# Graph attention layer and mean-aggregation layer with layer normalisation and residuals

A Trainium2 kernel in raw Bass, and a series of changes to it. Each change is traced through the code, then its result is given.

The kernel runs five blocks in turn on 4096 nodes (NT = 32, NB = 4, NB1 = 8, R = 32 attention rounds). The first block normalises `x`, transposes the adjacency mask into `maskT` and writes its diagonal; the second splits per-head values into BF16/FP16 `parts`, stores them in `vals`, and multiplies weights into `fused`. The third block forms masked attention in PSUM and joins each round on gpsimd, and the last two compute the aggregation layer. One large buffer, `region`, serves in turn as `XH`, `mt`, `x1` with `at`, and `m1b`. Within a block, semaphore counts order the engines and the DMAs; a barrier of the five engines closes each block, and DMA transfers are ordered by waits on semaphores that DMAs raise.

## The inputs

The reference program's inputs, by name, type and shape:

~~~text
x: float32 [4096, 512]
adj: int32 [4096, 4096]
L0_gnn_W: float32 [512, 512]
L0_gnn_a_src: float32 [8, 64]
L0_gnn_a_dst: float32 [8, 64]
L1_gnn_W_self: float32 [512, 512]
L1_gnn_b_self: float32 [512]
L1_gnn_W_nb: float32 [512, 512]
L1_gnn_b_nb: float32 [512]
L1_gnn_W_comb: float32 [1024, 512]
L1_gnn_b_comb: float32 [512]
~~~

## The kernel

This version passes the check below. Parts that the changes do not touch are left out, as marked.

~~~python
import concourse.bass as bass
from concourse import mybir
from contextlib import ExitStack
F32 = mybir.dt.float32
BF16 = mybir.dt.bfloat16
FP16 = mybir.dt.float16
I32 = mybir.dt.int32
ALU = mybir.AluOpType
ACT = mybir.ActivationFunctionType
AX = mybir.AxisListType
RMAX = bass.bass_isa.ReduceOp.max
P = 128
F = 512
FC = F // P
H = 8
D = F // H
DE = D + 1
PP, PM = 3, 2
VP, VALW = PP * DE, (PP + PM) * DE
GSCALE = 2.0 ** 4
MSCALE = 2.0 ** 8
SLOPE = 0.2
EPS = 1e-5
BIG = float(2 ** 60)
IB = 1024
KB = IB // P
IB1 = 512
G = 2
LG = 4
RS, RM = 8, 4
BANKS = 8
def build(nc, x, adj, W, a_src, a_dst, W_self, b_self, W_nb, b_nb, W_comb, b_comb, out):
    N = x.shape[0]
    NT = N // P
    NB = N // IB
    NB1 = N // IB1
    NG = NT // G
    NL = NT // LG
    JQ = N // 4
    TQ = JQ // P
    TI = IB1 // P
    CB = TQ * TI * P // 1024
    def dram(name, shape, dt):
        return nc.dram_tensor(name, shape, dt, kind="Internal").ap()
# ... lines 45 to 51 left out
    with whole:
        def sem(name):
            return whole.enter_context(nc.semaphore(name))
        def sb(ctx, name, shape, dt):
            return ctx.enter_context(nc.sbuf_tensor(name, shape, dt))
        PS = whole.enter_context(nc.psum_tensor("PS", [P, BANKS, 512], F32))
        def bank16(b, dt):
            return PS[:, b, :].bitcast(dt)
# ... lines 60 to 65 left out
        c_i = sb(whole, "c_i", [P, H, NT], F32)
        bias_j = sb(whole, "bias_j", [P, NB, H, NT], F32)
        region = sb(whole, "region", [P, NT * F], F32)
        XH = region[:].rearrange("p (t f) -> p t f", t=NT)
        mt = region[:].bitcast(BF16).rearrange("p (t i) -> p t i", t=NT)
        x1 = region[:, 0:2 * KB * F].rearrange("p (e k f) -> p e k f", e=2, k=KB)
        at = region[:, 2 * KB * F:].rearrange("p (e h k d) -> p e h k d", e=2, h=H, k=KB)
        m1b = region[:, 2 * KB * F:].bitcast(BF16).rearrange("p (t i) -> p t i", t=NT)
        fused = sb(whole, "fused", [P, 2 * FC + 1, F], F32)
        dg_bf = dg_0 = fused[:, 0:NT * P // (2 * F), :].bitcast(BF16).rearrange("p k (t c) -> p (k t) c", c=P)
        dg_in = fused[:, FC:FC + NT * P // (2 * F), :].bitcast(I32).rearrange("p k (t c) -> p (k t) c", c=P)
        with ExitStack() as ctx:
            Wl = sb(ctx, "Wl", [P, FC, F], F32)
            WT = sb(ctx, "WT", [P, FC, F], F32)
            Wa = sb(ctx, "Wa", [P, FC, 2 * H], F32)
            a_blk = sb(ctx, "a_blk", [P, FC, 2 * H], F32)
            rstd = sb(ctx, "rstd", [P, NT], F32)
# ... lines 83 to 86 left out
            adj_in = sb(ctx, "adj_in", [P, 2, TI, JQ], I32)
            mask = sb(ctx, "mask", [P, 2, TI, JQ], BF16)
            stage = sb(ctx, "stage", [P, 2, TQ, IB1], BF16)
            half1, half2, half3 = (sb(ctx, f"half{i}", [P, TI, JQ >> i], BF16) for i in (1, 2, 3))
            h0 = sb(ctx, "h0", [P, 2, F], F32)
            h0T = sb(ctx, "h0T", [P, 2, FC, P], F32)
            degq = sb(ctx, "degq", [P, NT, 4], F32)
            dg_T = sb(ctx, "dg_T", [P, NT, P], BF16)
            XP = 4
            x_in = [sem(f"x_in{i}") for i in range(XP)]
            w_in, a_in, ident_set, a_cleared, w_ps, w_copied, stats_done, var_ready, sd_ready, norm_ready = (
                sem(n) for n in ("w_in", "a_in", "ident_set", "a_cleared", "w_ps", "w_copied", "stats_done", "var_ready",
                                 "sd_ready", "norm_ready"))
            adj_ld = [sem(f"adj_ld{i}") for i in range(2)]
            stage_out = [sem(f"stage_out{i}") for i in range(2)]
            mask_ready, trans_done, stage_ready, h0_ready, h0T_ps, h0T_ready, h_ps, h_copied, ds_copied, halved, deg_done = (
                sem(n) for n in ("mask_ready", "trans_done", "stage_ready", "h0_ready", "h0T_ps", "h0T_ready", "h_ps",
                                 "h_copied", "ds_copied", "halved", "deg_done"))
            dg_ld, dg_cast, dg_ps, dg_copied, dg_out = (sem(n) for n in ("dg_ld", "dg_cast", "dg_ps", "dg_copied", "dg_out"))
            B_H0T, B_H, B_DS = 4, 5, 6
            def row(a, n):
                return a[:, bass.ds(n, 1), :].rearrange("p o f -> p (o f)")
            def diagonal(a, first, tiles):
                return bass.AP(tensor=a.tensor, offset=first * (P * N + P), ap=[[N, P], [P * N + P, tiles], [1, P]])
            with nc.Block() as block:
                @block.sync
                def _(sp):
                    sp.dma_start(Wl[:], W.rearrange("(c p) f -> p c f", p=P)).then_inc(w_in, 16)
                    n = NT // XP
                    for i in range(XP):
                        sp.dma_start(XH[:, i * n:(i + 1) * n, :],
                                     x[i * n * P:(i + 1) * n * P, :].rearrange("(t p) f -> p t f", p=P)).then_inc(x_in[i], 16)
                    for half in range(2):
                        sp.wait_ge(dg_cast, half)
                        sp.dma_start(dg_in, diagonal(adj, half * (NT // 2), NT // 2)).then_inc(dg_ld, 16)
                    with sp.Fori(0, NB1) as b:
                        for q in range(4):
                            sp.wait_ge(mask_ready, b * 4 + q + 1)
                            sp.dma_start(adj_in[:, q % 2],
                                         adj[bass.ds(b * IB1, IB1), q * JQ:(q + 1) * JQ].rearrange("(t p) c -> p t c", p=P)
                                         ).then_inc(adj_ld[q % 2], 16)
                @block.gpsimd
                def _(pool):
                    nc.gpsimd.memset(a_blk[:], 0.0).then_inc(a_cleared, 1)
                    nc.gpsimd.memset(identf[:], 0.0).then_inc(ident_set, 1)
                    nc.gpsimd.memset(identb[:], 0.0).then_inc(ident_set, 1)
                    pool.wait_ge(ident_set, 2)
                    for m in (identf, identb):
                        nc.gpsimd.affine_select(out=m[:], in_=m[:], compare_op=ALU.not_equal, fill=1.0, base=0,
                                                pattern=[[-1, P]], channel_multiplier=1).then_inc(ident_set, 1)
                    pool.wait_ge(dg_copied, 2)
                    pool.dma_start(diag_raw, dg_T[:]).then_inc(dg_out, 16)
                    for i in range(2):
                        pool.wait_ge(stage_out[i], 16 * 2 * NB1 + 16)
                    pool.dma_start(diagonal(maskT, 0, NT), dg_0).then_inc(dg_out, 16)
                @block.vector
                def _(dve):
                    dve.sem_inc(mask_ready, 2)
                    dve.sem_inc(h_copied, 1)
                    dve.sem_inc(ds_copied, 1)
                    dve.wait_ge(w_ps, 1)
                    nc.vector.tensor_copy(WT[:], PS[:, 0:FC, :]).then_inc(w_copied, 1)
# ... lines 149 to 155 left out
                    dve.wait_ge(stats_done, 2 * NT)
                    nc.vector.tensor_scalar(ve[:], mv[:, :, 1], EPS, None, ALU.add).then_inc(var_ready, 1)
                    step = [0]
                    def link(ins):
                        step[0] += 1
                        ins.then_inc(norm_ready, 1)
                        dve.wait_ge(norm_ready, step[0])
                    dve.wait_ge(sd_ready, 1)
                    link(nc.vector.reciprocal(rstd[:], sd[:]))
# ... lines 165 to 167 left out
                    link(nc.vector.tensor_tensor(rstd[:], rstd[:], tmp[:], ALU.mult))
                    link(nc.vector.scalar_tensor_tensor(out=nmr[:], in0=mv[:, :, 0], scalar=-1.0, in1=rstd[:],
                                                        op0=ALU.mult, op1=ALU.mult))
                    dve.wait_ge(w_ps, 2)
                    nc.vector.tensor_copy(Wa[:], PS[:, FC, 0:FC * 2 * H].rearrange("p (k h) -> p k h", k=FC)).then_inc(w_copied, 1)
                    for half in range(2):
                        dve.wait_ge(dg_ld, 16 * (half + 1))
                        o = half * (NT // 2)
                        nc.vector.tensor_scalar(dg_bf[:, o:o + NT // 2, :], dg_in, 0.0, None, ALU.is_gt).then_inc(dg_cast, 1)
                    dve.wait_ge(dg_ps, 1)
                    v = PS[:, 0:NT // 8, :].bitcast(BF16).rearrange("p b (t c) -> p (b t) c", c=P)
                    nc.vector.tensor_copy(dg_T[:], v).then_inc(dg_copied, 1)
                    dve.wait_ge(dg_copied, 1)
                    nc.vector.tensor_tensor(dg_0[:], dg_T[:], identb[:].unsqueeze(1).to_broadcast([P, NT, P]),
                                            ALU.max).then_inc(dg_copied, 1)
                    def cast(b, q, e):
                        dve.wait_ge(adj_ld[q % 2], (e + q // 2 + 1) * 16)
                        dve.wait_ge(trans_done, (b * 4 + q + 1) * CB)
                        nc.vector.tensor_scalar(mask[:, q % 2], adj_in[:, q % 2], 0.0, None, ALU.is_gt).then_inc(mask_ready, 1)
                    def degrees(b, q):
                        n = b * 4 + q
                        dve.wait_ge(mask_ready, n + 3)
                        src = mask[:, q % 2]
                        for i, dst in enumerate((half1, half2, half3)):
                            w = JQ >> (i + 1)
                            nc.vector.tensor_tensor(dst[:], src[:, :, 0:w], src[:, :, w:2 * w], ALU.add).then_inc(halved, 1)
                            dve.wait_ge(halved, n * 3 + i + 1)
                            src = dst
                        nc.vector.tensor_reduce(degq[:, bass.ds(b * TI, TI), q:q + 1].rearrange("p t o -> p (t o)"),
                                                half3[:], AX.X, ALU.add).then_inc(deg_done, 1)
                    def products_out(b, q):
                        n = b * 4 + q
                        dve.wait_ge(h_ps, n + 1)
                        nc.vector.tensor_scalar(row(XH, n), PS[:, B_H, :], 1.0, None, ALU.mult).then_inc(h_copied, 1)
                        nc.vector.tensor_copy(row(d_s, n), PS[:, B_DS, 0:2 * H]).then_inc(ds_copied, 1)
                    def quarters(b, last):
# ... lines 204 to 214 left out
                    dve.wait_ge(deg_done, 4 * NB1)
                    nc.vector.tensor_reduce(deg[:], degq[:], AX.X, ALU.add).then_inc(deg_done, 1)
                    dve.wait_ge(deg_done, 4 * NB1 + 1)
                    nc.vector.tensor_scalar(deg[:], deg[:], 1.0, GSCALE, ALU.max, ALU.mult).then_inc(deg_done, 1)
# ... lines 219 to 221 left out
                def _(act):
# ... lines 223 to 236 left out
                    with act.Fori(0, NB1) as b:
                        for q in range(4):
# ... lines 239 to 251 left out
                            act.dma_start(maskT[q * JQ:(q + 1) * JQ, bass.ds(b * IB1, IB1)].rearrange("(t p) c -> p t c", p=P),
                                          stage[:, q % 2]).then_inc(stage_out[q % 2], 16)
                @block.tensor
                def _(pe):
# ... lines 256 to 269 left out
                    pe.wait_ge(w_copied, 2)
                    pe.wait_ge(dg_cast, 2)
                    for t in range(NT):
                        last = nc.tensor.transpose(bank16(t // 8, BF16)[:, (t % 8) * P:(t % 8 + 1) * P], dg_bf[:, t, :], identb[:])
                    last.then_inc(dg_ps, 1)
                    pe.wait_ge(dg_copied, 1)
                    with pe.Fori(0, NB1) as b:
                        for q in range(4):
# ... lines 278 to 295 left out
                            for k in range(FC):
                                nc.tensor.matmul(PS[:, B_H, :], h0T[:, q % 2, k, :], WT[:, k, :], start=k == 0, stop=k == FC - 1)
                            for k in range(FC):
                                last = nc.tensor.matmul(PS[:, B_DS, 0:2 * H], h0T[:, q % 2, k, :], Wa[:, k, :],
                                                        start=k == 0, stop=k == FC - 1)
                            last.then_inc(h_ps, 1)
        with ExitStack() as ctx:
            bp = sb(ctx, "bp", [P, H, NT], F32)
            bm = sb(ctx, "bm", [P, H, NT], F32)
            dc = sb(ctx, "dc", [P, H, NT], F32)
            t_i = sb(ctx, "t_i", [P, H, NT], F32)
            lk = sb(ctx, "lk", [P, H, NT], F32)
            dmax = sb(ctx, "dmax", [P, H], F32)
# ... lines 309 to 311 left out
            Wp = sb(ctx, "Wp", [P, FC, F], F32)
            WpT = sb(ctx, "WpT", [P, FC, F], F32)
            Wc = sb(ctx, "Wc", [P, FC, F], F32)
            bcol = sb(ctx, "bcol", [P, 2 * FC], F32)
            bwide = sb(ctx, "bwide", [P, 2 * FC, P], F32)
            bc_row = sb(ctx, "bc_row", [P, F], F32)
            sb(ctx, "clear", [P, 256], F32)
            parts = sb(ctx, "parts", [P, 2, NT, VALW], BF16)
            dmax_ready, dall_ready, small, exp_done, sT_ps, sT_ready, s_out = (
                sem(n) for n in ("dmax_ready", "dall_ready", "small", "exp_done", "sT_ps", "sT_ready", "s_out"))
            val_ready, hi_ready, rest_ready, mid_ready, minus_ready, plus_ready = (
                sem(n) for n in ("val_ready", "hi_ready", "rest_ready", "mid_ready", "minus_ready", "plus_ready"))
            parts_out = [sem(f"parts_out{i}") for i in range(2)]
            b_in, wide, fused_ps, fused_copied = (sem(n) for n in ("b_in", "wide", "fused_ps", "fused_copied"))
            wp_in = [sem(f"wp_in{i}") for i in range(2)]
            wc_in = [sem(f"wc_in{i}") for i in range(2)]
            B_W, B_BIAS = 2, 7
# ... lines 329 to 331 left out
            def part(e, i):
                p = parts[:, e, :, i * DE:(i + 1) * DE]
                return p if i < PP else p.bitcast(FP16)
            with nc.Block() as block:
                @block.sync
                def _(sp):
                    for e in range(2):
                        sp.sem_inc(parts_out[e], 16)
                    sp.dma_start(Wp[:], W_self.rearrange("(c p) f -> p c f", p=P)).then_inc(wp_in[0], 16)
                    sp.dma_start(Wc[:], W_comb[0:F, :].rearrange("(c p) f -> p c f", p=P)).then_inc(wc_in[0], 16)
                    sp.wait_ge(sT_ready, 1)
                    for b in range(NB):
                        sp.dma_start(s_rows[b].rearrange("h (k p) -> k h p", p=P), s_T[b * KB:(b + 1) * KB]).then_inc(s_out, 16)
                    for h in range(H - 1):
                        if h == 1:
                            sp.wait_ge(fused_ps, 1)
                            sp.dma_start(Wp[:], W_nb.rearrange("(c p) f -> p c f", p=P)).then_inc(wp_in[1], 16)
                        if h == 3:
                            sp.wait_ge(fused_ps, 2)
                            sp.dma_start(Wc[:], W_comb[F:2 * F, :].rearrange("(c p) f -> p c f", p=P)).then_inc(wc_in[1], 16)
                        sp.wait_ge(minus_ready, h + 1)
                        sp.wait_ge(plus_ready, h + 3)
                        sp.dma_start(vals[h], parts[:, h % 2]).then_inc(parts_out[h % 2], 16)
                    sp.wait_ge(parts_out[0], 16 + 16 * (H // 2))
                    sp.wait_ge(parts_out[1], 16 * (H // 2))
                    sp.wait_ge(s_out, 16 * NB)
                @block.gpsimd
                def _(pool):
                    with nc.allow_non_contiguous_dma(reason="bias columns"):
                        pool.dma_start(bcol[:, 0:FC], b_self.rearrange("(c p) -> p c", p=P)).then_inc(b_in, 16)
                        pool.dma_start(bcol[:, FC:], b_nb.rearrange("(c p) -> p c", p=P)).then_inc(b_in, 16)
                    pool.dma_start(bc_row[:], b_comb.rearrange("(o f) -> o f", o=1).to_broadcast([P, F])).then_inc(b_in, 16)
                    pool.wait_ge(dmax_ready, 1)
                    nc.gpsimd.partition_all_reduce(dall[:], dmax[:], P, RMAX).then_inc(dall_ready, 1)
                    pool.wait_ge(b_in, 48)
                    nc.gpsimd.tensor_copy(bwide[:], bcol[:].unsqueeze(2).to_broadcast([P, 2 * FC, P])).then_inc(wide, 1)
                    pool.sem_inc(plus_ready, 2)
                    with pool.Fori(0, H // 2) as hp:
                        for e in range(2):
                            pool.wait_ge(mid_ready, hp * 2 + e + 1)
                            nc.gpsimd.tensor_tensor(part(e, 2), val[:, e, 0], part(e, 1), ALU.subtract).then_inc(plus_ready, 1)
                @block.tensor
                def _(pe):
                    for h in range(H):
                        last = nc.tensor.transpose(PS[0:NT, h // 4, (h % 4) * P:(h % 4 + 1) * P], d_s[:, :, H + h], identf[:])
                    last.then_inc(sT_ps, 1)
                    for i in range(2):
                        pe.wait_ge(wp_in[i], 16)
                        if i:
                            pe.wait_ge(fused_copied, 2)
                        for k in range(FC):
                            for c in range(FC):
                                last = nc.tensor.transpose(PS[:, B_W + k, c * P:(c + 1) * P], Wp[:, c, k * P:(k + 1) * P], identf[:])
                        last.then_inc(fused_ps, 1)
                        pe.wait_ge(wc_in[i], 16)
                        pe.wait_ge(wide, 1)
                        for c in range(FC):
                            nc.tensor.matmul(PS[:, B_BIAS, :], bwide[:, i * FC + c, :], Wc[:, c, :],
                                             start=i == 0 and c == 0, stop=i == 1 and c == FC - 1)
                        pe.wait_ge(fused_copied, 2 * i + 1)
                        for k in range(FC):
                            for c in range(FC):
                                last = nc.tensor.matmul(PS[:, B_W + k, :], WpT[:, c, k * P:(k + 1) * P], Wc[:, c, :],
                                                        start=c == 0, stop=c == FC - 1)
                        last.then_inc(fused_ps, 1)
                @block.vector
                def _(dve):
                    step = [0]
                    def link(ins):
                        step[0] += 1
                        ins.then_inc(small, 1)
                        dve.wait_ge(small, step[0])
                    nc.vector.tensor_reduce(dmax[:], d_v, AX.X, ALU.max).then_inc(dmax_ready, 1)
                    for b in range(NB):
# ... lines 406 to 419 left out
                    with dve.Fori(0, H // 2) as hp:
# ... lines 421 to 425 left out
                        def rest(e):
                            dve.wait_ge(hi_ready, hp * 4 + e * 2 + 1)
                            nc.vector.tensor_tensor(val[:, e, 0], val[:, e, 0], part(e, 0), ALU.subtract).then_inc(rest_ready, 1)
                        def minus_rest(e):
                            dve.wait_ge(hi_ready, hp * 4 + e * 2 + 2)
                            nc.vector.tensor_tensor(part(e, 4), val[:, e, 1], part(e, 3), ALU.subtract).then_inc(minus_ready, 1)
                        dve.wait_ge(plus_ready, hp * 2 + 1)
                        value(0, 0)
                        value(0, 1)
                        rest(0)
                        dve.wait_ge(plus_ready, hp * 2 + 2)
                        value(1, 0)
                        minus_rest(0)
# ... lines 439 to 441 left out
                    dve.wait_ge(fused_copied, 5)
                    nc.vector.tensor_tensor(fused[:, 2 * FC, :], fused[:, 2 * FC, :], bc_row[:], ALU.add).then_inc(wide, 1)
                @block.scalar
                def _(act):
                    def copied(dst, b0, banks, done):
                        act.wait_ge(fused_ps, done)
                        nc.scalar.activation(dst, PS[:, b0:b0 + banks, :], ACT.Copy).then_inc(fused_copied, 1)
# ... lines 449 to 454 left out
                    for hp in range(H // 2):
                        def hi(e, s):
                            act.wait_ge(val_ready, hp * 4 + e * 2 + s + 1)
                            nc.scalar.activation(part(e, s * PP), val[:, e, s], ACT.Copy).then_inc(hi_ready, 1)
                        def mid(e):
                            act.wait_ge(rest_ready, hp * 2 + e + 1)
                            nc.scalar.activation(part(e, 1), val[:, e, 0], ACT.Copy).then_inc(mid_ready, 1)
                        act.wait_ge(parts_out[0], (hp + 1) * 16)
                        hi(0, 0)
                        hi(0, 1)
                        mid(0)
                        act.wait_ge(parts_out[1], (hp + 1) * 16)
                        hi(1, 0)
                        hi(1, 1)
                        mid(1)
                        i = hp // 2
                        if hp == 1:
                            act.wait_ge(dg_out, 32)
                        if hp % 2 == 0:
                            copied(WpT[:], B_W, FC, 2 * i + 1)
                        else:
                            copied(fused[:, i * FC:(i + 1) * FC, :], B_W, FC, 2 * i + 2)
                    copied(fused[:, 2 * FC, :].unsqueeze(1), B_BIAS, 1, 4)
        m1_ld = [whole.enter_context(nc.semaphore(f"m1_ld{i}")) for i in range(2)]
        m1_dg = [whole.enter_context(nc.semaphore(f"m1_dg{i}")) for i in range(2)]
        def load_mask(sp, m1_, e, b, count):
            sp.dma_start(m1_[:], maskT[:, bass.ds(b * IB1, IB1)].rearrange("(t p) i -> p t i", p=P)).then_inc(m1_ld[e], 16)
            sp.wait_ge(m1_ld[e], count * 16)
            for ti in range(TI):
                sp.dma_start(m1_[:, bass.ds(b * TI + ti, 1), ti * P:(ti + 1) * P],
                             diag_raw[:, bass.ds(b * TI + ti, 1), :]).then_inc(m1_dg[e], 16)
        x_ld = [sem(f"x_ld{i}") for i in range(2)]
        at_ld = [sem(f"at_ld{i}") for i in range(2)]
        def load_x(sp, b, e):
            sp.dma_start(x1[:, e], x[bass.ds(b * IB, IB), :].rearrange("(k p) f -> p k f", p=P)).then_inc(x_ld[e], 16)
        def load_attention(sp, b, e):
            sp.dma_start(at[:, e].rearrange("p h k d -> p h (k d)"),
                         attn[bass.ds(b, 1)].rearrange("o h p c -> (o p) h c")).then_inc(at_ld[e], 16)
        R = NB * H
        with ExitStack() as ctx:
# ... lines 495 to 505 left out
            mt_ld = [sem(f"mt_ld{i}") for i in range(2)]
            vt_ld = [sem(f"vt_ld{i}") for i in range(2)]
            srow_ld, srow_used, step_ready, mp_ready, mm_ready, bank_done, acc_ready, acc_free, join, o_out, set_up = (
                sem(n) for n in ("srow_ld", "srow_used", "step_ready", "mp_ready", "mm_ready", "bank_done",
                                 "acc_ready", "acc_free", "join", "o_out", "set_up"))
            ROUND = NG * KB
            JOIN = 7
            bias_f = bias_j[:].rearrange("p b h t -> p (b h t)")
            with nc.Block() as block:
                @block.sync
                def _(sp):
                    def load_srow(b, h):
                        r = b * H + h
                        sp.wait_ge(srow_ld, (r + 1) * 16)
                        sp.wait_ge(srow_used, r + 1)
                        sp.dma_start(srow[:, bass.ds(r % 2, 1)].rearrange("p o i -> p (o i)"),
                                     s_rows[bass.ds(b, 1), bass.ds(h, 1)].rearrange("o q i -> (o q) i").to_broadcast([P, IB])
                                     ).then_inc(srow_ld, 16)
                    def load_groups(b, h, with_mask):
                        r = b * H + h
                        for l in range(NL):
                            js = slice(l * LG, (l + 1) * LG)
                            sp.wait_ge(bank_done, r * ROUND + (l + 1) * (LG // G) * KB)
                            sp.wait_ge(vt_ld[l % 2], (r * (NL // 2) + l // 2 + 1) * 16)
                            sp.dma_start(vt[:, js, :], vals[bass.ds(h, 1), :, js, :].rearrange("o p t c -> (o p) t c")
                                         ).then_inc(vt_ld[l % 2], 16)
                            if with_mask:
                                sp.wait_ge(mt_ld[l % 2], (b * (NL // 2) + l // 2 + 1) * 16)
                                sp.dma_start(mt[:, js, :], maskT[l * LG * P:(l + 1) * LG * P, bass.ds(b * IB, IB)]
                                             .rearrange("(t p) i -> p t i", p=P)).then_inc(mt_ld[l % 2], 16)
                    for ld in (srow_ld, *vt_ld, *mt_ld):
                        sp.sem_inc(ld, 16)
                    with sp.Fori(0, NB) as b:
                        load_srow(b, 0)
                        load_groups(b, 0, True)
                        sp.wait_ge(parts_out[1], 16 + 16 * (H // 2))
                        with sp.Fori(1, H) as h:
                            load_srow(b, h)
                            load_groups(b, h, False)
                    sp.wait_ge(mm_ready, R * NG)
                    load_x(sp, 0, 0)
                    load_attention(sp, 0, 0)
                @block.scalar
                def _(act):
                    act.sem_inc(srow_used, 2)
                    act.sem_inc(acc_ready, KB)
                    def steps(r, c):
                        for u in range(RS):
# ... lines 554 to 588 left out
                def _(dve):
                    dve.sem_inc(mp_ready, RS)
                    with dve.Fori(0, NB) as b:
                        with dve.Fori(0, H) as h:
                            with dve.Fori(0, NG // RS) as c:
                                def group(u):
                                    return (b * H + h) * NG + c * RS + u, mt[:, bass.ds(c * (RS * G) + u * G, G), :]
                                def plus(u):
                                    n, m_ = group(u)
                                    l = u * G // LG
                                    dve.wait_ge(step_ready, n + 1)
                                    dve.wait_ge(mt_ld[l % 2], (b * (NL // 2) + c * (RS * G // LG // 2) + l // 2 + 2) * 16)
                                    dve.wait_ge(bank_done, ROUND - (RM - 1) * KB + n * KB)
                                    nc.vector.tensor_tensor(mp[:, u % RM], stp[:, u], m_, ALU.min).then_inc(mp_ready, 1)
                                def minus(u):
                                    n, m_ = group(u)
                                    dve.wait_ge(mp_ready, n + RS + 1)
                                    nc.vector.tensor_tensor(mm[:, u % RM], m_, mp[:, u % RM], ALU.subtract).then_inc(mm_ready, 1)
                                for u in range(0, RS, 2):
                                    plus(u)
                                    plus(u + 1)
                                    minus(u)
                                    minus(u + 1)
                @block.tensor
                def _(pe):
                    pe.sem_inc(bank_done, ROUND)
                    def group(r, c, u, opens):
                        l = u * G // LG
                        pe.wait_ge(vt_ld[l % 2], (r * (NL // 2) + c * (RM * G // LG // 2) + l // 2 + 2) * 16)
                        pe.wait_ge(mm_ready, r * NG + c * RM + u + 1)
                        for k in range(KB):
                            if opens:
                                pe.wait_ge(acc_ready, r * KB + k + 1)
                            for j in range(G):
                                v = vt[:, bass.ds(c * (RM * G) + u * G + j, 1), :].rearrange("p o c -> p (o c)")
                                first = opens and j == 0
                                nc.tensor.matmul(PS[:, k, 0:VP], mp[:, u, j, k * P:(k + 1) * P], v[:, 0:VP],
                                                 start=first, stop=not first, skip_group_check=True)
                                last = nc.tensor.matmul(PS[:, k, VP:VALW], mm[:, u, j, k * P:(k + 1) * P], v[:, VP:VALW].bitcast(FP16),
                                                        start=False, stop=True, skip_group_check=True)
                            last.then_inc(bank_done, 1)
                    with pe.Fori(0, R) as r:
                        for u in range(RM):
                            group(r, 0, u, u == 0)
                        with pe.Fori(1, NG // RM) as c:
                            for u in range(RM):
                                group(r, c, u, False)
                @block.gpsimd
                def _(pool):
                    nc.gpsimd.memset(minus1[:], -1.0).then_inc(set_up, 1)
                    pool.wait_ge(set_up, 1)
                    pool.sem_inc(acc_free, 1)
                    with pool.Fori(0, NB) as b:
                        with pool.Fori(0, H) as h:
                            r = b * H + h
                            def step(n, ins, *also):
                                ins.then_inc(join, 1)
                                pool.wait_ge(join, r * JOIN + n)
                            def rows_of(c):
                                return c[:, bass.ds(h, 1), bass.ds(b * KB, KB)].rearrange("p o k -> p (o k)").unsqueeze(2) \
                                    .to_broadcast([P, KB, DE])
                            pool.wait_ge(acc_ready, (r + 2) * KB)
                            step(1, nc.gpsimd.tensor_tensor(whole_s[:], acc[:, :, 0:PP + 1:PP, :], acc[:, :, 1:PP + 2:PP, :], ALU.add))
                            step(2, nc.gpsimd.tensor_tensor(whole_s[:, :, 0, :], whole_s[:, :, 0, :], acc[:, :, 2, :], ALU.add))
                            pool.sem_inc(acc_free, 1)
                            step(3, nc.gpsimd.tensor_tensor(whole_s[:, :, 0, :], whole_s[:, :, 0, :], rows_of(a_i), ALU.mult))
                            step(4, nc.gpsimd.tensor_tensor(whole_s[:, :, 1, :], whole_s[:, :, 1, :], rows_of(c_i), ALU.mult))
                            step(5, nc.gpsimd.tensor_tensor(joined[:], whole_s[:, :, 0, :], whole_s[:, :, 1, :], ALU.add))
                            step(6, nc.gpsimd.tensor_tensor(rden[:], joined[:, :, D], minus1[:], ALU.pow))
                            pool.wait_ge(o_out, (r + 1) * 16)
                            step(7, nc.gpsimd.tensor_tensor(o_sb[:], joined[:, :, 0:D], rden[:].unsqueeze(2).to_broadcast([P, KB, D]),
                                                            ALU.mult))
        layer1 = ExitStack()
        gh = sb(layer1, "gh", [P, NT, F], FP16)
        gl = sb(layer1, "gl", [P, NT, F], FP16)
        m1a = sb(layer1, "m1a", [P, NT, IB1], BF16)
        with ExitStack() as ctx:
# ... lines 666 to 680 left out
            LN = 7
            PAIR = 2 * KB
            NPAIR = NB // 2
            with nc.Block() as block:
                @block.sync
                def _(sp):
                    def store(b, bp, e):
                        sp.wait_ge(x1_ready, (b + 1) * KB)
                        sp.dma_start(x1_self[bass.ds(b * KB, KB), :, 0, :].rearrange("k p f -> p k f"), x1[:, e]).then_inc(x1_out[e], 16)
                        for k in range(KB):
                            sp.wait_ge(self_ready, 2 + b * KB + k + 1)
                            sp.dma_start(x1_self[bass.ds(b * KB + k, 1), :, 1, :].rearrange("o p f -> (o p) f"),
                                         sf[:, k % 2]).then_inc(sf_out[k % 2], 16)
                        sp.wait_ge(x1_out[e], (bp + 2) * 16)
                    for e in range(2):
                        sp.sem_inc(x1_out[e], 16)
                        sp.sem_inc(sf_out[e], 16)
                    load_x(sp, 1, 1)
                    load_attention(sp, 1, 1)
                    load_mask(sp, m1a, 0, 0, 1)
                    with sp.Fori(0, NPAIR - 1) as bp:
                        for e in range(2):
                            store(bp * 2 + e, bp, e)
                            load_x(sp, bp * 2 + e + 2, e)
                            load_attention(sp, bp * 2 + e + 2, e)
                    for e in range(2):
                        store(NB - 2 + e, NPAIR - 1, e)
                    for e in range(2):
                        sp.wait_ge(sf_out[e], 16 * NT // 2 + 16)
                @block.vector
                def _(dve):
                    def residual(b, bp, e, k):
# ... lines 713 to 715 left out
                        nc.vector.tensor_tensor(x1[:, e, k].rearrange("p (h d) -> p h d", d=D),
                                                x1[:, e, k].rearrange("p (h d) -> p h d", d=D),
                                                at[:, e, :, k, :], ALU.add).then_inc(x1_ready, 1)
                        dve.wait_ge(x1_ready, b * KB + k + 1)
                        nc.vector.bn_stats(stats1[:, k], x1[:, e, k]).then_inc(st1, 1)
# ... lines 721 to 741 left out
                    def products_out(b, k):
                        t = b * KB + k
                        dve.wait_ge(both_ps, t + 3)
                        dve.wait_ge(sf_out[k % 2], (b * (KB // 2) + k // 2 + 1) * 16)
                        nc.vector.tensor_tensor(sf[:, k % 2], PS[:, 2 + k % 2, :], bias_row, ALU.add).then_inc(self_ready, 1)
                        dve.wait_ge(gh_ready, t + 1)
                        nc.vector.scalar_tensor_tensor(out=gl[:, bass.ds(t, 1)].rearrange("p o f -> p (o f)"), in0=PS[:, 4 + k % 2, :],
# ... lines 749 to 834 left out
                    for k in range(KB):
                        t = (NB - 1) * KB + k
                        if k < KB - 1:
                            transposes(t + 1, k + 1)
                        products(t, k)
        with ExitStack() as ctx:
            xs = sb(ctx, "xs", [P, 4, 2, F], F32)
            fin = sb(ctx, "fin", [P, 2, F], F32)
            xs_ld = [sem(f"xs_ld{i}") for i in range(TI)]
            fin_out = [sem(f"fin_out{i}") for i in range(2)]
            sum_ps, y_ready, fin_ready = (sem(n) for n in ("sum_ps", "y_ready", "fin_ready"))
            JL = 4
            with nc.Block() as block:
                @block.sync
                def _(sp):
                    load_mask(sp, m1b, 1, 1, 1)
                    with sp.Fori(0, NB1 // 2 - 1) as bp:
                        for e, m1_ in enumerate((m1a, m1b)):
                            sp.wait_ge(sum_ps, (bp * 2 + e + 1) * TI)
                            load_mask(sp, m1_, e, bp * 2 + 2 + e, bp + 2)
                @block.gpsimd
                def _(pool):
                    with pool.Fori(0, NB1) as b:
                        for ti in range(TI):
                            pool.wait_ge(fin_ready, b * TI + ti + 1)
                            pool.dma_start(xs[:, ti].rearrange("p s f -> p (s f)"),
                                           x1_self[bass.ds(b * TI + ti, 1)].rearrange("o p s f -> (o p) (s f)")).then_inc(xs_ld[ti], 16)
                @block.tensor
                def _(pe):
                    with pe.Fori(0, NB1 // 2) as bp:
                        for e, m1_ in enumerate((m1a, m1b)):
                            pe.wait_ge(m1_dg[e], (bp + 1) * 16 * TI)
                            for ti in range(TI):
                                pe.wait_ge(y_ready, (bp * 2 + e) * TI + ti + 1)
                                def tiles(j0, first, last_):
                                    for j in range(JL):
                                        for g_ in (gh, gl):
                                            ins = nc.tensor.matmul(
                                                PS[:, ti, :], m1_[:, bass.ds(j0 + j, 1), ti * P:(ti + 1) * P].rearrange("p o c -> p (o c)"),
                                                g_[:, bass.ds(j0 + j, 1), :].rearrange("p o c -> p (o c)"),
                                                start=first and j == 0 and g_ is gh, stop=last_ and j == JL - 1 and g_ is gl)
                                    return ins
                                tiles(0, True, False)
                                with pe.Fori(JL, NT - JL, JL) as j0:
                                    tiles(j0, False, False)
                                tiles(NT - JL, False, True).then_inc(sum_ps, 1)
                @block.vector
                def _(dve):
                    dve.sem_inc(fin_ready, TI)
                    dve.sem_inc(y_ready, TI)
                    with dve.Fori(0, NB1) as b:
                        for ti in range(TI):
                            t = b * TI + ti
                            dve.wait_ge(xs_ld[ti], (b + 1) * 16)
                            dve.wait_ge(fin_out[ti % 2], (b * (TI // 2) + ti // 2 + 1) * 16)
                            dve.wait_ge(sum_ps, t + 1)
                            nc.vector.scalar_tensor_tensor(out=fin[:, ti % 2], in0=PS[:, ti, :], scalar=rdeg[:, bass.ds(t, 1)],
                                                           in1=xs[:, ti, 1, :], op0=ALU.mult, op1=ALU.add).then_inc(y_ready, 1)
                            dve.wait_ge(y_ready, t + TI + 1)
                            nc.vector.scalar_tensor_tensor(out=fin[:, ti % 2], in0=fin[:, ti % 2], scalar=0.0, in1=xs[:, ti, 0, :],
                                                           op0=ALU.max, op1=ALU.add).then_inc(fin_ready, 1)
                @block.scalar
                def _(act):
                    for e in range(2):
                        act.sem_inc(fin_out[e], 16)
                    with act.Fori(0, NB1) as b:
                        for ti in range(TI):
                            t = b * TI + ti
                            act.wait_ge(fin_ready, t + TI + 1)
                            act.dma_start(out[bass.ds(t * P, P), :], fin[:, ti % 2]).then_inc(fin_out[ti % 2], 16)
                    for e in range(2):
                        act.wait_ge(fin_out[e], NT // 2 * 16 + 16)
        layer1.close()
_INS = ["x", "adj", "L0_gnn_W", "L0_gnn_a_src", "L0_gnn_a_dst", "L1_gnn_W_self", "L1_gnn_b_self",
        "L1_gnn_W_nb", "L1_gnn_b_nb", "L1_gnn_W_comb", "L1_gnn_b_comb"]
def kernel(**inputs):
# ... lines 911 to 916 left out
    for name in _INS:
        a = _np.ascontiguousarray(inputs[name])
        arrays[f"in_{name}_dram"] = a
        args.append(nc.dram_tensor(f"in_{name}_dram", a.shape, _mybir.dt.from_np(a.dtype), kind="ExternalInput").ap())
    out = nc.dram_tensor("out_0_dram", inputs["x"].shape, _mybir.dt.float32, kind="ExternalOutput").ap()
# ... lines 922 to 925 left out
~~~

## The check

Each version is built for the chip and then run in the instruction-level simulator with its race detector on. The run must end, and the outputs must be finite and agree with the reference within bounds. A version can fail by a data race (a PSUM bank conflict among them), a semaphore race, a deadlock, NaN or inf, wrong values, a read of memory that it has not written, or a refusal by the build. The simulator fills memory that was never written with NaN and refuses most reads of bytes that still belong to an earlier tile.

## Change 1, to the kernel above

~~~diff
--- before.py
+++ after.py
@@ -468,8 +468,6 @@
                         hi(1, 1)
                         mid(1)
                         i = hp // 2
-                        if hp == 1:
-                            act.wait_ge(dg_out, 32)
                         if hp % 2 == 0:
                             copied(WpT[:], B_W, FC, 2 * i + 1)
                         else:
~~~

This removes the scalar engine's wait for `dg_out` to reach 32, which stood before its first copy into `fused`. Two things are to be checked: whether the DMA that reads `dg_0` has completed before `copied` writes `fused[:, 0:FC]`, and whether the DMA writes to `diag_raw` and `maskT` have completed before the later loads read those tensors.

In the first block gpsimd issues the store that reads `dg_0` last, and the second block's two `bcol` loads and `bc_row` load follow on the same queue. The Trainium skill, "DMA: Bandwidth & Descriptors", states that a gpsimd-issued DMA posts +1 from all 16 engines, and that this write lands only after every earlier write of that engine. So `pool.wait_ge(b_in, 48)`, three loads of 16, passes only once both `dg_out` stores have landed. Behind it come the `bwide` copy, `wide` at 1, `pe.wait_ge(wide, 1)`, the matmuls that bring `fused_ps` to 2, and the copy into `fused[:, 0:FC]`, which awaits 2. The read of `dg_0` is over by then.

Sync reads `maskT` and `diag_raw` in `load_groups` and `load_mask`, in later blocks. Before them it passes `sp.wait_ge(plus_ready, h + 3)`. Every raise of `plus_ready` follows gpsimd's `b_in` wait in program order, and the `diag_raw` store precedes the `dg_0` store on that queue. Both tensors are complete before sync loads them.

Verdict: it passes the check.

Result: the version passed the check.

## Change 2, on top of change 1

~~~diff
--- before.py
+++ after.py
@@ -71,9 +71,6 @@
         x1 = region[:, 0:2 * KB * F].rearrange("p (e k f) -> p e k f", e=2, k=KB)
         at = region[:, 2 * KB * F:].rearrange("p (e h k d) -> p e h k d", e=2, h=H, k=KB)
         m1b = region[:, 2 * KB * F:].bitcast(BF16).rearrange("p (t i) -> p t i", t=NT)
-        fused = sb(whole, "fused", [P, 2 * FC + 1, F], F32)
-        dg_bf = dg_0 = fused[:, 0:NT * P // (2 * F), :].bitcast(BF16).rearrange("p k (t c) -> p (k t) c", c=P)
-        dg_in = fused[:, FC:FC + NT * P // (2 * F), :].bitcast(I32).rearrange("p k (t c) -> p (k t) c", c=P)
         with ExitStack() as ctx:
             Wl = sb(ctx, "Wl", [P, FC, F], F32)
             WT = sb(ctx, "WT", [P, FC, F], F32)
@@ -91,7 +88,10 @@
             h0 = sb(ctx, "h0", [P, 2, F], F32)
             h0T = sb(ctx, "h0T", [P, 2, FC, P], F32)
             degq = sb(ctx, "degq", [P, NT, 4], F32)
+            dg_in = sb(ctx, "dg_in", [P, NT // 2, P], I32)
+            dg_bf = sb(ctx, "dg_bf", [P, NT, P], BF16)
             dg_T = sb(ctx, "dg_T", [P, NT, P], BF16)
+            dg_0 = dg_bf
             XP = 4
             x_in = [sem(f"x_in{i}") for i in range(XP)]
             w_in, a_in, ident_set, a_cleared, w_ps, w_copied, stats_done, var_ready, sd_ready, norm_ready = (
@@ -118,7 +118,7 @@
                                      x[i * n * P:(i + 1) * n * P, :].rearrange("(t p) f -> p t f", p=P)).then_inc(x_in[i], 16)
                     for half in range(2):
                         sp.wait_ge(dg_cast, half)
-                        sp.dma_start(dg_in, diagonal(adj, half * (NT // 2), NT // 2)).then_inc(dg_ld, 16)
+                        sp.dma_start(dg_in[:], diagonal(adj, half * (NT // 2), NT // 2)).then_inc(dg_ld, 16)
                     with sp.Fori(0, NB1) as b:
                         for q in range(4):
                             sp.wait_ge(mask_ready, b * 4 + q + 1)
@@ -138,7 +138,8 @@
                     pool.dma_start(diag_raw, dg_T[:]).then_inc(dg_out, 16)
                     for i in range(2):
                         pool.wait_ge(stage_out[i], 16 * 2 * NB1 + 16)
-                    pool.dma_start(diagonal(maskT, 0, NT), dg_0).then_inc(dg_out, 16)
+                    pool.dma_start(diagonal(maskT, 0, NT), dg_0[:]).then_inc(dg_out, 16)
+                    pool.wait_ge(dg_out, 32)
                 @block.vector
                 def _(dve):
                     dve.sem_inc(mask_ready, 2)
@@ -173,7 +174,7 @@
                     for half in range(2):
                         dve.wait_ge(dg_ld, 16 * (half + 1))
                         o = half * (NT // 2)
-                        nc.vector.tensor_scalar(dg_bf[:, o:o + NT // 2, :], dg_in, 0.0, None, ALU.is_gt).then_inc(dg_cast, 1)
+                        nc.vector.tensor_scalar(dg_bf[:, o:o + NT // 2, :], dg_in[:], 0.0, None, ALU.is_gt).then_inc(dg_cast, 1)
                     dve.wait_ge(dg_ps, 1)
                     v = PS[:, 0:NT // 8, :].bitcast(BF16).rearrange("p b (t c) -> p (b t) c", c=P)
                     nc.vector.tensor_copy(dg_T[:], v).then_inc(dg_copied, 1)
@@ -299,6 +300,7 @@
                                 last = nc.tensor.matmul(PS[:, B_DS, 0:2 * H], h0T[:, q % 2, k, :], Wa[:, k, :],
                                                         start=k == 0, stop=k == FC - 1)
                             last.then_inc(h_ps, 1)
+        fused = sb(whole, "fused", [P, 2 * FC + 1, F], F32)
         with ExitStack() as ctx:
             bp = sb(ctx, "bp", [P, H, NT], F32)
             bm = sb(ctx, "bm", [P, H, NT], F32)
@@ -541,8 +543,9 @@
                             load_srow(b, h)
                             load_groups(b, h, False)
                     sp.wait_ge(mm_ready, R * NG)
-                    load_x(sp, 0, 0)
-                    load_attention(sp, 0, 0)
+                    for e in range(2):
+                        load_x(sp, e, e)
+                        load_attention(sp, e, e)
                 @block.scalar
                 def _(act):
                     act.sem_inc(srow_used, 2)
~~~

This gives `dg_in` and `dg_bf` buffers in the first scope, allocates `fused` after it, adds a gpsimd wait on `dg_out`, and loads both halves of `x1` and `at` at the attention block's end. Two things are to be checked: whether the DMAs reading `dg_T` and `dg_0` finish before their bytes are reused, and whether each load into `x1[:, 1]` and `at[:, 1]` is ordered against that half's readers.

One store reads `dg_T[:]` and one reads `dg_0[:]`, and each adds 16 to `dg_out`. The new `pool.wait_ge(dg_out, 32)` is gpsimd's last line in the first block, ahead of the barrier that closes it. `fused` and the second-scope buffers are written after that barrier, so these reads are over in time.

At the attention block's end sync passes `sp.wait_ge(mm_ready, R * NG)`, and the loop issues `load_x(sp, 1, 1)`, which writes `x1[:, 1]` and adds 16 to `x_ld[1]`. The layer-1 block still holds its own `load_x(sp, 1, 1)`, and sync waits for nothing on `x_ld[1]` between the two. The Trainium skill, "DMA: Bandwidth & Descriptors", states that a later DMA on one queue may finish its write before an earlier one. Two writes to the same bytes of `region` are therefore unordered. `load_attention(sp, 1, 1)` is doubled too, but its repeat is issued after this one. The harm is real: `residual` adds into `x1[:, e, k]` in place, and the second load can put raw rows back. The version has a data race.

Verdict: it fails with a data race.

Result: the version failed with a data race.

~~~text
RaceCondition: Single-core race (core 0)
WRITE(region) without proper synchronization with prior op WRITE(region) that updates x_ld1 to 16, but this WRITE only waited on x_ld1 >= 0. Both are SDMA packets (numbered per (queue, engine) ring, over the whole run, in the order their producers registered them): prior is packets on HWDGE queue of SP (qSPDynamicHW) engines 0,1,2,3,4,5,6,7,8,9,10,11,12,13,14,15 (#376 on engine 0); current is packets on HWDGE queue of SP (qSPDynamicHW) engines 0,1,2,3,4,5,6,7,8,9,10,11,12,13,14,15 (#378 on engine 0): same ring (engine 0), but no packet from #376 up to (not including) #378 carries DMB or WB, an [cut]
[cut]
~~~

## Change 3, to the kernel above

This one passes the check and is taken as given; a later change starts from it.

~~~diff
--- before.py
+++ after.py
@@ -118,7 +118,7 @@
                                      x[i * n * P:(i + 1) * n * P, :].rearrange("(t p) f -> p t f", p=P)).then_inc(x_in[i], 16)
                     for half in range(2):
                         sp.wait_ge(dg_cast, half)
-                        sp.dma_start(dg_in, diagonal(adj, half * (NT // 2), NT // 2)).then_inc(dg_ld, 16)
+                        sp.dma_start(dg_in[:], diagonal(adj, half * (NT // 2), NT // 2)).then_inc(dg_ld, 16)
                     with sp.Fori(0, NB1) as b:
                         for q in range(4):
                             sp.wait_ge(mask_ready, b * 4 + q + 1)
~~~

## Change 4, on top of change 3

~~~diff
--- before.py
+++ after.py
@@ -71,9 +71,6 @@
         x1 = region[:, 0:2 * KB * F].rearrange("p (e k f) -> p e k f", e=2, k=KB)
         at = region[:, 2 * KB * F:].rearrange("p (e h k d) -> p e h k d", e=2, h=H, k=KB)
         m1b = region[:, 2 * KB * F:].bitcast(BF16).rearrange("p (t i) -> p t i", t=NT)
-        fused = sb(whole, "fused", [P, 2 * FC + 1, F], F32)
-        dg_bf = dg_0 = fused[:, 0:NT * P // (2 * F), :].bitcast(BF16).rearrange("p k (t c) -> p (k t) c", c=P)
-        dg_in = fused[:, FC:FC + NT * P // (2 * F), :].bitcast(I32).rearrange("p k (t c) -> p (k t) c", c=P)
         with ExitStack() as ctx:
             Wl = sb(ctx, "Wl", [P, FC, F], F32)
             WT = sb(ctx, "WT", [P, FC, F], F32)
@@ -91,7 +88,10 @@
             h0 = sb(ctx, "h0", [P, 2, F], F32)
             h0T = sb(ctx, "h0T", [P, 2, FC, P], F32)
             degq = sb(ctx, "degq", [P, NT, 4], F32)
+            dg_in = sb(ctx, "dg_in", [P, NT // 2, P], I32)
+            dg_bf = sb(ctx, "dg_bf", [P, NT, P], BF16)
             dg_T = sb(ctx, "dg_T", [P, NT, P], BF16)
+            dg_0 = dg_bf
             XP = 4
             x_in = [sem(f"x_in{i}") for i in range(XP)]
             w_in, a_in, ident_set, a_cleared, w_ps, w_copied, stats_done, var_ready, sd_ready, norm_ready = (
@@ -138,7 +138,8 @@
                     pool.dma_start(diag_raw, dg_T[:]).then_inc(dg_out, 16)
                     for i in range(2):
                         pool.wait_ge(stage_out[i], 16 * 2 * NB1 + 16)
-                    pool.dma_start(diagonal(maskT, 0, NT), dg_0).then_inc(dg_out, 16)
+                    pool.dma_start(diagonal(maskT, 0, NT), dg_0[:]).then_inc(dg_out, 16)
+                    pool.wait_ge(dg_out, 32)
                 @block.vector
                 def _(dve):
                     dve.sem_inc(mask_ready, 2)
@@ -173,7 +174,7 @@
                     for half in range(2):
                         dve.wait_ge(dg_ld, 16 * (half + 1))
                         o = half * (NT // 2)
-                        nc.vector.tensor_scalar(dg_bf[:, o:o + NT // 2, :], dg_in, 0.0, None, ALU.is_gt).then_inc(dg_cast, 1)
+                        nc.vector.tensor_scalar(dg_bf[:, o:o + NT // 2, :], dg_in[:], 0.0, None, ALU.is_gt).then_inc(dg_cast, 1)
                     dve.wait_ge(dg_ps, 1)
                     v = PS[:, 0:NT // 8, :].bitcast(BF16).rearrange("p b (t c) -> p (b t) c", c=P)
                     nc.vector.tensor_copy(dg_T[:], v).then_inc(dg_copied, 1)
@@ -299,6 +300,7 @@
                                 last = nc.tensor.matmul(PS[:, B_DS, 0:2 * H], h0T[:, q % 2, k, :], Wa[:, k, :],
                                                         start=k == 0, stop=k == FC - 1)
                             last.then_inc(h_ps, 1)
+        fused = sb(whole, "fused", [P, 2 * FC + 1, F], F32)
         with ExitStack() as ctx:
             bp = sb(ctx, "bp", [P, H, NT], F32)
             bm = sb(ctx, "bm", [P, H, NT], F32)
@@ -468,8 +470,6 @@
                         hi(1, 1)
                         mid(1)
                         i = hp // 2
-                        if hp == 1:
-                            act.wait_ge(dg_out, 32)
                         if hp % 2 == 0:
                             copied(WpT[:], B_W, FC, 2 * i + 1)
                         else:
@@ -543,8 +543,9 @@
                             load_srow(b, h)
                             load_groups(b, h, False)
                     sp.wait_ge(mm_ready, R * NG)
-                    load_x(sp, 0, 0)
-                    load_attention(sp, 0, 0)
+                    for e in range(2):
+                        load_x(sp, e, e)
+                        load_attention(sp, e, e)
                 @block.scalar
                 def _(act):
                     act.sem_inc(srow_used, 2)
@@ -695,8 +696,6 @@
                     for e in range(2):
                         sp.sem_inc(x1_out[e], 16)
                         sp.sem_inc(sf_out[e], 16)
-                    load_x(sp, 1, 1)
-                    load_attention(sp, 1, 1)
                     load_mask(sp, m1a, 0, 0, 1)
                     with sp.Fori(0, NPAIR - 1) as bp:
                         for e in range(2):
~~~

This moves `dg_in` and `dg_bf` into the first scope, allocates `fused` after it, moves the wait for `dg_out` from scalar to gpsimd, and moves the second `load_x` and `load_attention` one block earlier. Two things are to be checked: whether reads of `dg_T` and `dg_0` end before second-scope buffers overwrite them, and whether `region` and `attn` are ready for the earlier loads into half 1.

`dg_T[:]` and `dg_0[:]` are each read by one gpsimd store, and each store adds 16 to `dg_out`. `pool.wait_ge(dg_out, 32)` now ends gpsimd's first-block function, ahead of the closing barrier. `fused` and the second-scope buffers are written only in later blocks, so both reads come first and scalar needs no wait before `copied`.

`sp.wait_ge(mm_ready, R * NG)` asks for 512, one per `minus`, and each `minus` follows its `plus` through `mp_ready`, so no read of `mt` is left in `region`. The last `plus`, n = 511, needed `bank_done` at 128 - 24 + 4088 = 4192. The tensor engine had thus finished 508 groups, past the opening of round 31, which awaits `acc_ready` 256: 8 preset and 31 rounds copied into `acc`. `acc` holds one round and is handed back through `acc_free` after step 2. Gpsimd had therefore passed step 7 of round 28, with `o_out` at 464: 16 preset and 28 rounds stored. Block 1 of `attn` is rounds 8 to 15. Half 1 is still loaded once, from finished data.

Verdict: it passes the check.

Result: the version passed the check.

## Change 5, to the kernel above

~~~diff
--- before.py
+++ after.py
@@ -73,7 +73,7 @@
         m1b = region[:, 2 * KB * F:].bitcast(BF16).rearrange("p (t i) -> p t i", t=NT)
         fused = sb(whole, "fused", [P, 2 * FC + 1, F], F32)
         dg_bf = dg_0 = fused[:, 0:NT * P // (2 * F), :].bitcast(BF16).rearrange("p k (t c) -> p (k t) c", c=P)
-        dg_in = fused[:, FC:FC + NT * P // (2 * F), :].bitcast(I32).rearrange("p k (t c) -> p (k t) c", c=P)
+        dg_in0 = fused[:, FC:FC + NT * P // (2 * F), :].bitcast(I32).rearrange("p k (t c) -> p (k t) c", c=P)
         with ExitStack() as ctx:
             Wl = sb(ctx, "Wl", [P, FC, F], F32)
             WT = sb(ctx, "WT", [P, FC, F], F32)
@@ -92,6 +92,7 @@
             h0T = sb(ctx, "h0T", [P, 2, FC, P], F32)
             degq = sb(ctx, "degq", [P, NT, 4], F32)
             dg_T = sb(ctx, "dg_T", [P, NT, P], BF16)
+            dg_in = (dg_in0, stage[:, 0].bitcast(I32).rearrange("p t (a c) -> p (t a) c", c=P))
             XP = 4
             x_in = [sem(f"x_in{i}") for i in range(XP)]
             w_in, a_in, ident_set, a_cleared, w_ps, w_copied, stats_done, var_ready, sd_ready, norm_ready = (
@@ -102,7 +103,8 @@
             mask_ready, trans_done, stage_ready, h0_ready, h0T_ps, h0T_ready, h_ps, h_copied, ds_copied, halved, deg_done = (
                 sem(n) for n in ("mask_ready", "trans_done", "stage_ready", "h0_ready", "h0T_ps", "h0T_ready", "h_ps",
                                  "h_copied", "ds_copied", "halved", "deg_done"))
-            dg_ld, dg_cast, dg_ps, dg_copied, dg_out = (sem(n) for n in ("dg_ld", "dg_cast", "dg_ps", "dg_copied", "dg_out"))
+            dg_ld = [sem(f"dg_ld{i}") for i in range(2)]
+            dg_cast, dg_ps, dg_copied, dg_out = (sem(n) for n in ("dg_cast", "dg_ps", "dg_copied", "dg_out"))
             B_H0T, B_H, B_DS = 4, 5, 6
             def row(a, n):
                 return a[:, bass.ds(n, 1), :].rearrange("p o f -> p (o f)")
@@ -117,8 +119,7 @@
                         sp.dma_start(XH[:, i * n:(i + 1) * n, :],
                                      x[i * n * P:(i + 1) * n * P, :].rearrange("(t p) f -> p t f", p=P)).then_inc(x_in[i], 16)
                     for half in range(2):
-                        sp.wait_ge(dg_cast, half)
-                        sp.dma_start(dg_in, diagonal(adj, half * (NT // 2), NT // 2)).then_inc(dg_ld, 16)
+                        sp.dma_start(dg_in[half], diagonal(adj, half * (NT // 2), NT // 2)).then_inc(dg_ld[half], 16)
                     with sp.Fori(0, NB1) as b:
                         for q in range(4):
                             sp.wait_ge(mask_ready, b * 4 + q + 1)
@@ -138,7 +139,7 @@
                     pool.dma_start(diag_raw, dg_T[:]).then_inc(dg_out, 16)
                     for i in range(2):
                         pool.wait_ge(stage_out[i], 16 * 2 * NB1 + 16)
-                    pool.dma_start(diagonal(maskT, 0, NT), dg_0).then_inc(dg_out, 16)
+                    pool.wait_ge(dg_out, 16)
                 @block.vector
                 def _(dve):
                     dve.sem_inc(mask_ready, 2)
@@ -171,9 +172,9 @@
                     dve.wait_ge(w_ps, 2)
                     nc.vector.tensor_copy(Wa[:], PS[:, FC, 0:FC * 2 * H].rearrange("p (k h) -> p k h", k=FC)).then_inc(w_copied, 1)
                     for half in range(2):
-                        dve.wait_ge(dg_ld, 16 * (half + 1))
+                        dve.wait_ge(dg_ld[half], 16)
                         o = half * (NT // 2)
-                        nc.vector.tensor_scalar(dg_bf[:, o:o + NT // 2, :], dg_in, 0.0, None, ALU.is_gt).then_inc(dg_cast, 1)
+                        nc.vector.tensor_scalar(dg_bf[:, o:o + NT // 2, :], dg_in[half], 0.0, None, ALU.is_gt).then_inc(dg_cast, 1)
                     dve.wait_ge(dg_ps, 1)
                     v = PS[:, 0:NT // 8, :].bitcast(BF16).rearrange("p b (t c) -> p (b t) c", c=P)
                     nc.vector.tensor_copy(dg_T[:], v).then_inc(dg_copied, 1)
@@ -355,8 +356,11 @@
                     sp.wait_ge(parts_out[0], 16 + 16 * (H // 2))
                     sp.wait_ge(parts_out[1], 16 * (H // 2))
                     sp.wait_ge(s_out, 16 * NB)
+                    sp.wait_ge(dg_out, 32)
                 @block.gpsimd
                 def _(pool):
+                    pool.sem_inc(plus_ready, 2)
+                    pool.dma_start(diagonal(maskT, 0, NT), dg_0).then_inc(dg_out, 16)
                     with nc.allow_non_contiguous_dma(reason="bias columns"):
                         pool.dma_start(bcol[:, 0:FC], b_self.rearrange("(c p) -> p c", p=P)).then_inc(b_in, 16)
                         pool.dma_start(bcol[:, FC:], b_nb.rearrange("(c p) -> p c", p=P)).then_inc(b_in, 16)
@@ -365,7 +369,6 @@
                     nc.gpsimd.partition_all_reduce(dall[:], dmax[:], P, RMAX).then_inc(dall_ready, 1)
                     pool.wait_ge(b_in, 48)
                     nc.gpsimd.tensor_copy(bwide[:], bcol[:].unsqueeze(2).to_broadcast([P, 2 * FC, P])).then_inc(wide, 1)
-                    pool.sem_inc(plus_ready, 2)
                     with pool.Fori(0, H // 2) as hp:
                         for e in range(2):
                             pool.wait_ge(mid_ready, hp * 2 + e + 1)
~~~

This places the second diagonal half in `stage[:, 0]`, splits `dg_ld` in two, issues the `maskT` diagonal write in the next block, and raises `plus_ready` earlier there. Two things are to be checked: whether the cast of `dg_in[1]` finishes before `stage[:, 0]` takes its first transposed tile, and whether the `dg_0` DMA completes before `fused` is overwritten and `maskT` is read.

`stage[:, 0]` holds 8 x 512 BF16, 8 KiB a partition, which is 16 x 128 I32. Vector reads it in the half-1 cast after `dve.wait_ge(dg_ld[half], 16)`, a full count on a semaphore of its own. `stage` later takes transposes of `mask`, and `mask` is first written by `cast`, which vector issues behind `dve.wait_ge(dg_ps, 1)`. The tensor engine raises `dg_ps` behind `pe.wait_ge(dg_cast, 2)`, and the second `dg_cast` count is the completion of that half-1 cast. The cast is over before any transposed tile exists.

Gpsimd issues the `dg_0` store at the head of the second block, having waited for both `stage_out` counts and for `dg_out` 16 in the first. The two stores make 32. `act.wait_ge(dg_out, 32)` still stands before the copy into `fused[:, 0:FC]`, and `sp.wait_ge(dg_out, 32)` ends sync's function ahead of the next block's `maskT` loads. The moved `pool.sem_inc(plus_ready, 2)` still runs once, so `h + 3` still means h + 1 subtracts. Each overwrite and each read has its wait.

Verdict: it passes the check.

Result: the version passed the check.

## Change 6, on top of change 5

~~~diff
--- before.py
+++ after.py
@@ -369,6 +369,7 @@
                     nc.gpsimd.partition_all_reduce(dall[:], dmax[:], P, RMAX).then_inc(dall_ready, 1)
                     pool.wait_ge(b_in, 48)
                     nc.gpsimd.tensor_copy(bwide[:], bcol[:].unsqueeze(2).to_broadcast([P, 2 * FC, P])).then_inc(wide, 1)
+                    pool.sem_inc(plus_ready, 2)
                     with pool.Fori(0, H // 2) as hp:
                         for e in range(2):
                             pool.wait_ge(mid_ready, hp * 2 + e + 1)
~~~

This adds a `pool.sem_inc(plus_ready, 2)` after the `bwide` copy, while the one at the start of the same gpsimd function stays. Two things are to be checked: whether the sync engine's wait for `plus_ready` at `h + 3` implies that `part(e, 2)` of that head is written, and whether the vector engine's waits on `plus_ready` keep `value` from overwriting `val[:, e, 0]` before gpsimd has read it.

`plus_ready` receives 2 at the head of the gpsimd function and 2 more after the `bwide` copy, so it stands at 4 before the first subtract. For head 0 sync waits for `minus_ready` 1 and `plus_ready` 3. `minus_rest(0)` raises the former after `hi_ready` 2, which covers scalar's `hi(0, 0)` and `hi(0, 1)` only. The latter is met with no subtract done. In the version it starts from, 3 needed the first subtract, which follows `mid_ready` 1. Now nothing orders scalar's next write, `mid(0)` into `part(0, 1)`, or gpsimd's write of `part(0, 2)`, before `sp.dma_start(vals[h], parts[:, h % 2])` reads them.

Vector's `dve.wait_ge(plus_ready, hp * 2 + 1)` asks for 3 at hp = 1, and 4 passes it too. `value(0, 0)` may then overwrite `val[:, 0, 0]` before gpsimd reads it for head 0. That second fault lies in the second trip, while the store of head 0 belongs to the first. The store's read of `parts` against `mid(0)` is met first, and it is a data race.

Verdict: it fails with a data race.

Result: the version failed with a data race.

~~~text
RaceCondition: Single-core race (core 0)
READ(parts) without proper synchronization with prior op WRITE(parts) which is Activation instruction #248, but this READ is only synchronized with Activation instructions through #247. The current op is SDMA packets on HWDGE queue of SP (qSPDynamicHW) engines 0,1,2,3,4,5,6,7,8,9,10,11,12,13,14,15 (#45 on engine 0).
Prior Instruction I-1377 : ACT Activation wait:S[rest_ready]>=1 out=[dt.bfloat16@parts_set+65:[[20800, 128], [325, 32], [1, 65]]] in=[dt.float32@val_set:[[8320, 128], [1, 2080]], 0, 1, 0] func=ActivationFunctionType.Copy  update:S[mid_ready]++1
[cut]
~~~

## Change 7, to the kernel above

~~~diff
--- before.py
+++ after.py
@@ -510,6 +510,7 @@
                                  "acc_ready", "acc_free", "join", "o_out", "set_up"))
             ROUND = NG * KB
             JOIN = 7
+            joined = whole_s[:, :, 0, :]
             bias_f = bias_j[:].rearrange("p b h t -> p (b h t)")
             with nc.Block() as block:
                 @block.sync
@@ -653,7 +654,7 @@
                             pool.sem_inc(acc_free, 1)
                             step(3, nc.gpsimd.tensor_tensor(whole_s[:, :, 0, :], whole_s[:, :, 0, :], rows_of(a_i), ALU.mult))
                             step(4, nc.gpsimd.tensor_tensor(whole_s[:, :, 1, :], whole_s[:, :, 1, :], rows_of(c_i), ALU.mult))
-                            step(5, nc.gpsimd.tensor_tensor(joined[:], whole_s[:, :, 0, :], whole_s[:, :, 1, :], ALU.add))
+                            step(5, nc.gpsimd.tensor_tensor(joined, whole_s[:, :, 0, :], whole_s[:, :, 1, :], ALU.add))
                             step(6, nc.gpsimd.tensor_tensor(rden[:], joined[:, :, D], minus1[:], ALU.pow))
                             pool.wait_ge(o_out, (r + 1) * 16)
                             step(7, nc.gpsimd.tensor_tensor(o_sb[:], joined[:, :, 0:D], rden[:].unsqueeze(2).to_broadcast([P, KB, D]),
@@ -838,7 +839,7 @@
                             transposes(t + 1, k + 1)
                         products(t, k)
         with ExitStack() as ctx:
-            xs = sb(ctx, "xs", [P, 4, 2, F], F32)
+            xs = region[:, 0:TI * 2 * F].rearrange("p (t s f) -> p t s f", t=TI, s=2)
             fin = sb(ctx, "fin", [P, 2, F], F32)
             xs_ld = [sem(f"xs_ld{i}") for i in range(TI)]
             fin_out = [sem(f"fin_out{i}") for i in range(2)]
~~~

This makes `joined` a view of `whole_s[:, :, 0, :]`, so step 5 writes over one of its inputs, and makes `xs` a view of the start of `region`. Two things are to be checked: whether `joined` holds its sum until steps 6 and 7 have read it, and whether the bytes under `xs` are disjoint from `m1b` and free of pending `x1` accesses when the loads begin.

`whole_s[:, :, 0, :]` is the first input and the output of step 5 at the same elements, so each element is read before its own place is written. Step 6 reads `joined[:, :, D]` and step 7 reads `joined[:, :, 0:D]`. After each instruction `step` makes gpsimd wait until `join` reaches r * 7 + n, with JOIN = 7. The next write to `whole_s` is step 1 of the following round, issued after `join` has reached r * 7 + 7. The sum stands until both readers are done.

`xs` covers 4 * 2 * 512 = 4096 columns of `region`, exactly `x1[:, 0]`, while `m1b` begins at column 2 * 8 * 512 = 8192. The last DMA out of `x1[:, 0]` is in `store(NB - 2 + e, NPAIR - 1, e)` with e = 0. There `sp.wait_ge(x1_out[e], (bp + 2) * 16)` asks for 48: 16 preset and that half's two stores. Engine accesses to `x1` end at that block's barrier, and gpsimd loads `xs` only in the next block. The bytes are disjoint from `m1b` and idle.

Verdict: it passes the check.

Result: the version passed the check.

## Change 8, on top of change 4

~~~diff
--- before.py
+++ after.py
@@ -543,9 +543,8 @@
                             load_srow(b, h)
                             load_groups(b, h, False)
                     sp.wait_ge(mm_ready, R * NG)
-                    for e in range(2):
-                        load_x(sp, e, e)
-                        load_attention(sp, e, e)
+                    load_x(sp, 0, 0)
+                    load_attention(sp, 0, 0)
                 @block.scalar
                 def _(act):
                     act.sem_inc(srow_used, 2)
~~~

This replaces the loop over both halves at the end of the attention block's sync function with `load_x(sp, 0, 0)` and `load_attention(sp, 0, 0)` alone. Two things are to be checked: whether `x1[:, 1]` and `at[:, 1]` receive block 1, with `x_ld[1]` and `at_ld[1]` reaching the counts their readers await, and whether the remaining loads into `region` follow the last read of `mt`.

`x_ld[1]` and `at_ld[1]` are raised by loads with e = 1. The version it starts from issued block 1's pair at this spot and has none at the head of the layer-1 block. The first one left is `load_x(sp, bp * 2 + e + 2, e)` with bp = 0 and e = 1, which loads block 3 behind `store` for blocks 0 and 1. Half 1 never receives block 1, and both counts are 0.

For block 1 `residual` reads `x1[:, e, k]` with e = 1, so its wait, among the lines left out, needs a load's 16 on `x_ld[1]`, and vector parks. Sync's way to the next e = 1 load leads through `sp.wait_ge(self_ready, 2 + b * KB + k + 1)`, which is 3 for the first tile, and then `x1_ready` at 16, of which 8 are block 1's adds. Vector raises both, and while parked it raises neither. Sync waits for vector and vector for sync.

The remaining loads follow `sp.wait_ge(mm_ready, R * NG)`, all 512 `minus` counts, so they come after the last read of `mt`. The missing half alone deadlocks the kernel.

Verdict: it deadlocks.

Result: the version deadlocked.

~~~text
DeadlockException: Deadlock detected!
simulate(): machine quiescent with 6 timeline(s) still parked — deadlock:
  Core 0: SP waits for DVE, DVE waits for SP.
  The program has branches, so an instruction said to be still to come may never run.
  Core 0: SP is stuck at I-2960 (DMACopy, kernel.py:692): self_ready (Sem188) is 2 and must be >= 3. DVE I-3130 (TensorTensor, kernel.py:744) would add 1, but comes 6 instructions after I-3121, where DVE is stuck; 31 more instructions would add to it.
  Core 0: DVE is stuck at I-3121 (EventSemaphore, just before kernel.py:714): x_ld1 (Sem162) is 0 and must be >= 16. SP I-2997 (DMACopy, kernel.py:489) would add 16, but comes 19 instructions after I-2960, where SP is stuck.
[cut]
~~~
